# A change to a kernel

A Trainium2 kernel in raw Bass. Each change is traced through the code before it is run; then its result is given, and at the end why.

## The inputs

The reference program's inputs, by name, type and shape:

~~~text
x: float32 [6250, 256]
src: int32 [100000]
dst: int32 [100000]
edge_weight: float32 [100000]
L0_gnn_eps: float32 [1]
L0_gnn_W1: float32 [256, 256]
L0_gnn_b1: float32 [256]
L0_gnn_g1: float32 [256]
L0_gnn_be1: float32 [256]
L0_gnn_W2: float32 [256, 256]
L0_gnn_b2: float32 [256]
L0_gnn_g2: float32 [256]
L0_gnn_be2: float32 [256]
L0_ffn_Wr: float32 [256, 8]
L0_ffn_br: float32 [8]
L0_ffn_ln_g: float32 [8, 256]
L0_ffn_ln_b: float32 [8, 256]
L0_ffn_W1: float32 [8, 256, 1024]
L0_ffn_b1: float32 [8, 1024]
L0_ffn_W2: float32 [8, 1024, 256]
L0_ffn_b2: float32 [8, 256]
L1_gnn_c1_w1: float32 [256, 256]
L1_gnn_c1_b1: float32 [256]
L1_gnn_c1_w2: float32 [256, 256]
L1_gnn_c1_b2: float32 [256]
L1_gnn_c1_g: float32 [256]
L1_gnn_c1_b: float32 [256]
L1_gnn_bn1_g: float32 [256]
L1_gnn_bn1_b: float32 [256]
L1_gnn_c2_w1: float32 [256, 256]
L1_gnn_c2_b1: float32 [256]
L1_gnn_c2_w2: float32 [256, 256]
L1_gnn_c2_b2: float32 [256]
L1_gnn_c2_g: float32 [256]
L1_gnn_c2_b: float32 [256]
L1_gnn_bn2_g: float32 [256]
L1_gnn_bn2_b: float32 [256]
L1_ffn_sW1: float32 [256, 256]
L1_ffn_sb1: float32 [256]
L1_ffn_sW2: float32 [256, 128]
L1_ffn_sb2: float32 [128]
L1_ffn_sW3: float32 [128, 256]
L1_ffn_sb3: float32 [256]
L1_ffn_eW1: float32 [4, 256, 128]
L1_ffn_eb1: float32 [4, 128]
L1_ffn_eW2: float32 [4, 128, 64]
L1_ffn_eb2: float32 [4, 64]
L1_ffn_eW3: float32 [4, 64, 256]
L1_ffn_eb3: float32 [4, 256]
L1_ffn_gW: float32 [256, 4]
L1_ffn_gb: float32 [4]
~~~

## The kernel

This version passes the check below. Parts that the changes do not touch are left out, as marked.

~~~python
from contextlib import ExitStack
import numpy as np
import concourse.bass as bass
from concourse import mybir
F32 = mybir.dt.float32
I32 = mybir.dt.int32
I16 = mybir.dt.int16
BF16 = mybir.dt.bfloat16
ALU = mybir.AluOpType
ACT = mybir.ActivationFunctionType
AX = mybir.AxisListType
P = 128
N = 6250
D = 256
KD = D // P
NB = 50
FULL = N // P
REST = N - FULL * P
BLK = 2 * P
NJ = NB // 2
LAST = N - (NJ - 1) * BLK
EDGES = 100000
SRC, DST, WEIGHT = range(3)
EPT = 784
G = 4
NG = EPT // G
GE = G * P
GR = NG // 2
RING = 7
LEAD = 3
UN = 6
LR = RG = 3
# ... lines 33 to 41 left out
TOK = 256
MT = (2 * N - E8) // TOK + E8
SPARE = MT * TOK
TOKEN_ROWS = NB * P
COLS = SPARE // P
# ... lines 47 to 50 left out
def take(eng, sem, n=1):
    eng.wait_ge(sem, n)
    eng.sem_inc(sem, -n)
def chain(eng, ins, sem):
    ins.then_inc(sem, 1)
    take(eng, sem)
class Chip:
    pass
def stage(nc, fn, name):
    with ExitStack() as ctx:
        tag, used = f"{name}{nc.next_id()}", []
        def sb(what, shape, dt=F32):
            return ctx.enter_context(nc.sbuf_tensor(f"{tag}_{what}", shape, dt))
        def sem(what):
            used.append(nc.alloc_semaphore(f"{tag}_{what}"))
            return used[-1]
        with nc.Block() as block:
            fn(block, sb, sem)
        nc.clear_and_free_semaphores(used)
        nc.all_engine_barrier()
def flat(t):
    return t[:].rearrange("p a b -> p (a b)")
def carve(area, start, shape):
    size = int(np.prod(shape))
    v = area[:, start:start + size]
    if len(shape) == 2:
        v = v.rearrange("p (a b) -> p a b", b=shape[1])
    if len(shape) == 3:
        v = v.rearrange("p (a b c) -> p a b c", b=shape[1], c=shape[2])
    return v
# ... lines 81 to 87 left out
        order = (DST, SRC, WEIGHT)
# ... lines 89 to 91 left out
        at = 3 * size + ZERO
        turned = [af[0:GR, at + i * size:at + (i + 1) * size] for i in range(3)]
# ... lines 94 to 132 left out
        def _(act):
            act.wait_ge(edges_asked, 1)
            for lo in range(0, X_POOL, 8):
                load_x(act, lo, lo + 8, lo // 16)
            act.wait_ge(pads, 4)
            act.dma_start(c.X[0:REST, FULL, :], a["x"][FULL * P:N, :]).then_inc(c.x_in[3], 16)
# ... lines 139 to 162 left out
        def _(pe):
            pe.wait_ge(consts, 1)
            for n, i in enumerate(order):
                pe.wait_ge(floats, n + 1)
                for h in range(2):
                    for j in range(G):
                        mm = pe.transpose(c.ps[i * 2 + h][:, j * GR:(j + 1) * GR], by_lane(turned[i])[:, h, j, :],
                                          c.ident[0:GR, 0:GR])
                    mm.then_inc(list_turned, 1)
# ... lines 172 to 227 left out
def scattered_sum(nc, c, a):
# ... lines 229 to 231 left out
    def run(block, sb, sem):
        tf = flat(c.T)
        msg = carve(tf, 0, (LR * G, D))
        at = MSG + LR * GE // 2
# ... lines 236 to 256 left out
        go, done, mean_ready, centred = sem("go"), sem("done"), pair(sem, "mean_ready"), sem("centred")
# ... lines 258 to 373 left out
        def _(pe):
# ... lines 375 to 388 left out
            def now(i, h):
                s = h % 2
                lo, hi = tiles_of(mybir.EngineType.PE, i * UN + h)
# ... lines 392 to 404 left out
        def _(dve):
            tt, ts = dve.tensor_tensor, dve.tensor_scalar
            def lane_firsts(i, h):
# ... lines 408 to 411 left out
                for j in range(G):
                    ins = dve.scalar_tensor_tensor(same[r][:, j, :], lane[:, j * P:(j + 1) * P], c.edges[:, SRC, bass.ds(g * G + j, 1)],
# ... lines 414 to 419 left out
            def pick(g, s, key):
                take(dve, pick_free[s])
                for j in range(G):
                    ins = ts(picks[s][:, j, :], c.iota[:], key(j), c.edges[:, WEIGHT, bass.ds(g * G + j, 1)], ALU.is_equal, ALU.mult)
# ... lines 424 to 428 left out
            def now(i, h):
                g = i * UN + h
                lo, hi = tiles_of(mybir.EngineType.DVE, g)
# ... lines 432 to 443 left out
            def means(tiles, n):
# ... lines 445 to 447 left out
                dve.drain().then_inc(v, 1)
# ... lines 449 to 452 left out
            def statistics():
# ... lines 454 to 458 left out
                for t in late:
                    if t not in late_act:
                        ts(c.X[:, t, :], c.X[:, t, :], minus_mean[:, t:t + 1], None, ALU.add).then_inc(centred, 1)
                finish_stats(dve, go, done, c, v)
                dve.sem_inc(scaled, 1)
                dve.wait_ge(c.eps_in, 16)
                chain(dve, ts(c.eps[:], c.eps[:], 1.0, None, ALU.add), v)
                dve.wait_ge(par_turned, 2)
                dve.tensor_copy(c.pcol[:], c.ps[7][:, 0:2 * P]).then_inc(cols, 1)
            in_order(dve, ahead_of, now, statistics)
# ... lines 469 to 475 stand in the diff
    chain(dve, dve.tensor_tensor(st[:, :, 0], st[:, :, 1], st[:, :, 4], ALU.subtract), v)
    chain(dve, dve.scalar_tensor_tensor(st[:, :, 1], st[:, :, 0], 0.25, st[:, :, 0], ALU.mult, ALU.mult), v)
# ... lines 478 to 486 stand in the diff
        ins = act.activation(out[:, q, :], tile_at(c.X, t), ACT.Identity,
                             bias=c.shift[:, bass.ds(t, 1)], scale=c.rstd[:, bass.ds(t, 1)])
    return ins
def norm_tile(dve, out, c, t, scale):
    return dve.tensor_scalar(out, tile_at(c.X, t), c.mean[:, bass.ds(t, 1)], scale[:, bass.ds(t, 1)],
                             ALU.subtract, ALU.mult)
def root(act, go, done, x):
    take(act, go)
    act.sqrt(x[:], x[:]).then_inc(done, 1)
def segment_sum(nc, c, edges, take_from, add_to, ranges):
    def run(block, sb, sem):
        free = flat(c.T)
# ... lines 499 to 512 left out
        def _(pool):
            with pool.Fori(0, NG // RING):
                for h in range(RING):
                    take(pool, idx_ready[h])
                    for j in range(G):
                        pool.indirect_dma_start(msg[:, h * G + j, :], None, c.h_dram,
                                                bass.IndirectOffsetOnAxis(ap=idx[:, h, j:j + 1], axis=0)
                                                ).then_inc(landed[h], 16)
        @block.scalar
        def _(act):
# ... lines 523 to 526 left out
            def scale(q, h):
                act.wait_ge(landed[h], q * (16 * G) + 16 * G)
                for j in range(G):
                    m = msg[:, h * G + j, :]
                    ins = act.activation(m, m, ACT.Identity, scale=edge[:, h, WEIGHT, j:j + 1])
# ... lines 532 to 544 left out
        def _(pe):
            def products(h, s):
                take(pe, hot_ready[s])
                for j in range(G):
                    mm = pe.matmul(acc[s][:, 0:D], hot[:, s, j, :], msg[:, h * G + j, :],
                                   start=(j == 0), stop=(j == G - 1))
                mm.then_inc(summed[s], 1)
            with pe.Fori(0, NG // RING) as q:
                for h in range(RING):
                    take(pe, scaled[h])
                    products(h, h % 2)
                    lo, hi = node_tiles(mybir.EngineType.PE, q * RING + h)
# ... lines 557 to 560 left out
        def _(dve):
            def matrices(h, skip, s):
                cols = c.iota[:][:, None, :].to_broadcast([P, G, P])
                keys = edge[:, h, add_to, :][:, :, None].to_broadcast([P, G, P])
                if skip is None:
                    ins = dve.tensor_tensor(hot[:, s], cols, keys, ALU.is_equal)
                else:
                    ins = dve.scalar_tensor_tensor(hot[:, s], cols, c.first[:, bass.ds(skip, 1)], keys, ALU.add, ALU.is_equal)
                ins.then_inc(hot_ready[s], 1)
            def add(b, s):
                take(dve, summed[s])
                chain(dve, dve.tensor_tensor(tile_at(c.A, b), tile_at(c.A, b), acc[s][:, 0:D], ALU.add), v)
# ... lines 573 to 591 left out
def blocks(eng, body):
    with eng.Fori(0, NJ // 2) as q:
        body(q * 2, 0)
        body(q * 2 + 1, 1)
    body(NJ - 1, 0)
def ahead(eng, first, second):
    first(0)
    with eng.Fori(0, NJ // 2) as q:
        first(1)
        second(q * 2, 0)
        first(0)
        second(q * 2 + 1, 1)
    second(NJ - 1, 0)
# ... lines 605 to 616 left out
def pair(sem, name):
    return [sem(f"{name}{s}") for s in range(2)]
def cols_block(c, j):
    return c.T[:, :, bass.ds(j * BLK, BLK)]
def pcols(c, name, n=KD, skip=0):
    at = c.pat[name][0] + skip
    return c.pcol[:, at:at + n]
def turn_to_cols(pe, c, row, turn):
    for s in range(2):
        for k in range(KD):
            mm = pe.transpose(turn[:, k * BLK + s * P:k * BLK + (s + 1) * P], row[:, s, k * P:(k + 1) * P], c.ident[:])
    return mm
def store_cols(act, c, j, src, bias):
    for m in range(KD):
        ins = act.activation(c.T[:, m, bass.ds(j * BLK, BLK)], src[:, m * BLK:(m + 1) * BLK], ACT.Identity,
                             bias=bias[:, m:m + 1])
    return ins
def apply_affine(act, c, out, src, func):
    for m in range(KD):
        ins = act.activation(out[:, m, :], src[:, m, :], func, bias=c.affine[:, 1, m:m + 1], scale=c.affine[:, 0, m:m + 1])
    return ins
# ... lines 638 to 667 left out
        w, row = sb("w", [P, KD, D]), [sb(f"row{s}", [P, 2, D]) for s in range(2)]
# ... lines 669 to 671 left out
        turn, out = c.ps[0:2], c.ps[2:4]
        w_in, v, go, done, kept, stored = (sem(n) for n in ("w_in", "v", "go", "done", "kept", "stored"))
        row_ready, row_free = pair(sem, "row_ready"), pair(sem, "row_free")
        part_in, part_free = ([sem(f"{n}{r}") for r in range(RC)] for n in ("part_in", "part_free"))
        turned, in_t, prod, out_free = pair(sem, "turned"), sem("in_t"), pair(sem, "prod"), pair(sem, "out_free")
# ... lines 677 to 695 left out
            def copy(j):
                s = j % 2
                take(act, turned[s])
                act.sem_inc(row_free[s], 1)
                if j % CH == CH - 1:
                    act.sem_inc(part_free[j // CH % RC], 1)
                act.copy(cols_block(c, j), turn[s][:].rearrange("p (k n) -> p k n", k=KD)).then_inc(in_t, 1)
# ... lines 703 to 765 left out
def aggregate_product(nc, c, w_dram, bias, gamma, beta):
    def run(block, sb, sem):
        w, row = sb("w", [P, KD, D]), [sb(f"row{s}", [P, 2, D]) for s in range(2)]
        stats, agg = sb("stats", [P, KD, NJ, 6]), sb("agg", [P, KD, 2])
        turn, out = c.ps[0:2], c.ps[2:4]
        w_in, v, go, done, kept, stored = (sem(n) for n in ("w_in", "v", "go", "done", "kept", "stored"))
        row_ready, row_free = pair(sem, "row_ready"), pair(sem, "row_free")
        turned, in_t, prod, out_free = pair(sem, "turned"), sem("in_t"), pair(sem, "prod"), pair(sem, "out_free")
        @block.sync
        def _(sp):
            sp.dma_start(w[:], w_dram.rearrange("(k p) n -> p k n", p=P)).then_inc(w_in, 16)
            sp.wait_ge(w_in, 16)
        @block.gpsimd
        def _(pool):
            def rows(j, s):
                take(pool, row_free[s])
                pool.tensor_copy(row[s][:], c.A[:, bass.ds(j * 2, 2), :]).then_inc(row_ready[s], 1)
            blocks(pool, rows)
        @block.scalar
        def _(act):
            def store(j, s):
                take(act, prod[s])
                chain(act, store_cols(act, c, j, out[s], bias), kept)
                act.sem_inc(out_free[s], 1)
                act.sem_inc(stored, 1)
            blocks(act, store)
            root_affine(act, c, go, done)
        @block.tensor
        def _(pe):
            def turn_rows(s):
                take(pe, row_ready[s])
                turn_to_cols(pe, c, row[s], turn[s]).then_inc(turned[s], 1)
            def product(j, s):
                take(pe, in_t)
                take(pe, out_free[s])
                product_cols(pe, w, cols_block(c, j), out[s]).then_inc(prod[s], 1)
            pe.wait_ge(w_in, 16)
            ahead(pe, turn_rows, product)
        @block.vector
        def _(dve):
            def copy(j, s):
                take(dve, turned[s])
                dve.sem_inc(row_free[s], 1)
                dve.tensor_copy(cols_block(c, j), turn[s][:].rearrange("p (k n) -> p k n", k=KD)).then_inc(in_t, 1)
# ... lines 810 to 826 left out
def norm_product(nc, c, w_dram, bias, gamma, beta):
    def run(block, sb, sem):
# ... lines 829 to 831 left out
        w_in, v, go, done, stored = (sem(n) for n in ("w_in", "v", "go", "done", "stored"))
        normed, prod, out_free = sem("normed"), pair(sem, "prod"), pair(sem, "out_free")
        @block.sync
        def _(sp):
            sp.dma_start(w[:], w_dram.rearrange("(k p) n -> p k n", p=P)).then_inc(w_in, 16)
            sp.wait_ge(w_in, 16)
        @block.scalar
        def _(act):
            def norm(j, s):
                apply_affine(act, c, cols_block(c, j), cols_block(c, j), ACT.Relu).then_inc(normed, 1)
            blocks(act, norm)
            root_affine(act, c, go, done)
        @block.tensor
        def _(pe):
            def product(j, s):
                take(pe, normed)
                take(pe, out_free[s])
                product_cols(pe, w, cols_block(c, j), out[s]).then_inc(prod[s], 1)
            pe.wait_ge(w_in, 16)
            blocks(pe, product)
        @block.vector
        def _(dve):
            stat = stats_blocks(dve, c, stats, stored)
            def store(j, s, n=BLK):
                take(dve, prod[s])
                for m in range(KD):
                    ins = dve.tensor_scalar(c.T[:, m, bass.ds(j * BLK, BLK)], out[s][:, m * BLK:(m + 1) * BLK],
                                            bias[:, m:m + 1], None, ALU.add)
                ins.then_inc(stored, 1)
# ... lines 861 to 868 left out
            dve.drain().then_inc(v, 1)
# ... lines 870 to 872 left out
def norm_relu(nc, c, gamma, beta):
    def run(block, sb, sem):
        stats, agg = sb("stats", [P, KD, NJ, 6]), sb("agg", [P, KD, 2])
        v, go, done, stored = (sem(n) for n in ("v", "go", "done", "stored"))
        @block.scalar
        def _(act):
            with act.Fori(0, NJ) as j:
                apply_affine(act, c, cols_block(c, j), cols_block(c, j), ACT.Relu).then_inc(stored, 1)
            root_affine(act, c, go, done)
        @block.vector
        def _(dve):
            stat = stats_blocks(dve, c, stats, stored)
            with dve.Fori(0, NJ - 1) as j:
                stat(j, BLK)
# ... lines 887 to 941 stand in the diff
        col = [sb(f"col{s}", [P, KD, BLK]) for s in range(2)]
        row = [sb(f"row{s}", [P, 2, D]) for s in range(2)]
        rows = c.A
        turn, out = c.ps[0:2], c.ps[2:4]
        w_in, v, go, done, kept, stored = (sem(n) for n in ("w_in", "v", "go", "done", "kept", "stored"))
        h_out, stats_ready, row_free = sem("h_out"), sem("stats_ready"), pair(sem, "row_free")
        row_ready, turned, col_ready, col_free = (pair(sem, n) for n in ("row_ready", "turned", "col_ready", "col_free"))
        prod, out_free, added = pair(sem, "prod"), pair(sem, "out_free"), sem("added")
        @block.sync
        def _(sp):
            sp.dma_start(w[:], w_dram.rearrange("(k p) n -> p k n", p=P)).then_inc(w_in, 16)
            sp.dma_start(bias[:], b_dram[None, :].to_broadcast([P, D])).then_inc(w_in, 16)
            sp.wait_ge(w_in, 32)
            with sp.Fori(0, NJ) as j:
                take(sp, stored)
                sp.dma_start(c.h_dram[bass.ds(j * BLK, BLK), :].rearrange("(t p) d -> p t d", p=P),
                             rows[:, bass.ds(j * 2, 2), :]).then_inc(h_out, 16)
            sp.wait_ge(h_out, 16 * NJ)
        @block.scalar
        def _(act):
            if from_x:
                root(act, go, done, c.rstd)
                take(act, stats_ready)
                def norm(j, s):
                    take(act, row_free[s])
                    norm_block(act, c, row[s], j).then_inc(row_ready[s], 1)
            else:
                def norm(j, s):
                    take(act, col_free[s])
                    apply_affine(act, c, col[s], cols_block(c, j), ACT.Relu).then_inc(col_ready[s], 1)
            def relu(j, s):
                take(act, added)
                r = rows[:, bass.ds(j * 2, 2), :]
                act.activation(r, r, ACT.Relu).then_inc(stored, 1)
            two_ahead(act, norm, relu)
        @block.tensor
        def _(pe):
            def turn_rows(s):
                take(pe, row_ready[s])
                turn_to_cols(pe, c, row[s], turn[s]).then_inc(turned[s], 1)
            def product(j, s):
                take(pe, col_ready[s])
                take(pe, out_free[s])
                for q in range(2):
                    for k in range(KD):
                        mm = pe.matmul(out[s][:, q * D:(q + 1) * D], col[s][:, k, q * P:(q + 1) * P], w[:, k, :],
# ... lines 988 to 995 left out
        def _(dve):
            def copy(s):
                take(dve, turned[s])
                take(dve, col_free[s])
                dve.sem_inc(row_free[s], 1)
                dve.tensor_copy(col[s][:], turn[s][:].rearrange("p (k n) -> p k n", k=KD)).then_inc(col_ready[s], 1)
            def add(j, s):
                take(dve, prod[s])
                dve.sem_inc(col_free[s], 1)
                for q in range(2):
                    dve.tensor_tensor(tile_at(rows, j * 2 + q), out[s][:, q * D:(q + 1) * D], bias[:], ALU.add).then_inc(kept, 1)
                take(dve, kept, 2)
                dve.sem_inc(out_free[s], 1)
                dve.sem_inc(added, 1)
            for s in range(2):
                dve.sem_inc(col_free[s], 1)
                dve.sem_inc(out_free[s], 1)
            dve.wait_ge(w_in, 32)
            if from_x:
                finish_stats(dve, go, done, c, v)
                for s in range(2):
                    dve.sem_inc(row_free[s], 1)
                dve.sem_inc(stats_ready, 1)
                ahead(dve, copy, add)
            else:
                blocks(dve, add)
    stage(nc, run, "message_rows")
def bcast(ap, n):
# ... lines 1024 to 1048 stand in the diff
        idx = sb("idx", [P, NB, 2]) if moe else None
        idx_i, lane, column, value = (sb(n, [P, NB, 2], dt) if moe else None
                                      for n, dt in (("idx_i", I32), ("lane", F32), ("column", F32), ("value", F32)))
        slots = sb("slots", [P, COLS]) if moe else None
        lane_i, full, over = (sb(n, sh, dt) if moe else None
                              for n, sh, dt in (("lane_i", [P, NB, 2], I32), ("full", [P, COLS], F32), ("over", [P, COLS], F32)))
        row_of = sb("row_of", [P, NB]) if moe else None
        scale2, shift2 = (sb(n, [P, NB]) if moe else None for n in ("scale2", "shift2"))
# ... lines 1057 to 1063 left out
        def _(sp):
            sp.dma_start(wr[:], a[wr_name].rearrange("(k p) n -> p k n", p=P)).then_inc(w_in, 16)
            sp.dma_start(br[:], a[br_name][None, :].to_broadcast([P, ne])).then_inc(w_in, 16)
            sp.wait_ge(w_in, 32)
            if moe:
                tokens = c.xn_dram.rearrange("(p t) d -> p (t d)", t=NB)
                for q in range(NB // XC):
                    sp.wait_ge(x_ready, q + 1)
                    at = slice(q * XC * D, (q + 1) * XC * D)
                    sp.dma_start(tokens[:, at], flat(c.A)[:, at]).then_inc(x_out, 16)
                for k in range(2):
                    y = token_rows(c, k).rearrange("(p t) d -> p t d", t=NB)
                    sp.dma_start(y[REST:P, FULL:NB, :], c.A[REST:P, FULL:NB, :]).then_inc(x_out, 16)
                    sp.dma_start(y[0:REST, FULL + 1, :], c.A[0:REST, FULL + 1, :]).then_inc(x_out, 16)
# ... lines 1078 to 1084 left out
        def _(pool):
            pool.iota(eid, pattern=[[0, NB], [1, ne]], base=0, channel_multiplier=0,
                      allow_small_or_imprecise_dtypes=True).then_inc(iota_done, 1)
            if moe:
                pool.iota(tiles[:], pattern=[[1, COLS]], base=0, channel_multiplier=0,
                          allow_small_or_imprecise_dtypes=True).then_inc(iota_done, 1)
                pool.iota(row_of[:], pattern=[[1, NB]], base=SPARE, channel_multiplier=NB,
                          allow_small_or_imprecise_dtypes=True).then_inc(iota_done, 1)
                pool.iota(slots[:], pattern=[[P, COLS]], base=0, channel_multiplier=1,
                          allow_small_or_imprecise_dtypes=True).then_inc(iota_done, 1)
# ... lines 1095 to 1117 stand in the diff
                act.wait_ge(scale2_ready, 1)
                for t in range(NB):
                    ins = act.activation(c.A[:, t, :], c.X[:, t, :], ACT.Identity,
                                         bias=shift2[:, t:t + 1], scale=scale2[:, t:t + 1])
                    if t % XC == XC - 1:
                        ins.then_inc(x_ready, 1)
            else:
                take(act, exp_go)
                act.activation(q1, q1, ACT.Exp).then_inc(exp_done, 1)
# ... lines 1127 to 1144 stand in the diff
                pe.matmul(c.ps[5][:, 0:n3], c.ones[:], cand.rearrange("p t e -> p (t e)"), start=True, stop=True).then_inc(rank_done, 1)
                for q in range(n2 // HB):
                    r = q % HR
# ... lines 1148 to 1160 stand in the diff
                ts(scale2[:], scale2[:], EPS, None, ALU.add).then_inc(go, 1)
                take(dve, done)
                chain(dve, dve.reciprocal(scale2[:], scale2[:]), v)
# ... lines 1164 to 1193 stand in the diff
            chain(dve, dve.tensor_reduce(total, prob, AX.X, ALU.add), v)
            chain(dve, dve.reciprocal(total, total), v)
            chain(dve, tt(prob, prob, bcast(total, ne), ALU.mult), v)
            def choose(pick, p):
                chain(dve, dve.tensor_reduce(p, prob, AX.X, ALU.max), v)
                chain(dve, tt(cand, prob, bcast(p, ne), ALU.is_equal), v)
                chain(dve, dve.scalar_tensor_tensor(cand, cand, -BIG, eid, ALU.mult, ALU.add), v)
                chain(dve, dve.tensor_reduce(first, cand, AX.X, ALU.min), v)
# ... lines 1202 to 1210 left out
            else:
                chain(dve, tt(q1, p1, p1, ALU.subtract), v)
                tt(q2, p2, p1, ALU.subtract).then_inc(exp_go, 1)
# ... lines 1214 to 1231 left out
            here, there = cum, cum2
            step = 1
            while step < NB:
                chain(dve, dve.tensor_copy(there[:, 0:step, :], here[:, 0:step, :]), v)
                chain(dve, tt(there[:, step:NB, :], here[:, step:NB, :], here[:, 0:NB - step, :], ALU.add), v)
                here, there = there, here
# ... lines 1238 to 1263 left out
            for i in range(2):
                dve.scalar_tensor_tensor(value[:, :, i], row_of[:], float(i * TOKEN_ROWS), idx[:, :, i],
                                         ALU.add, ALU.subtract).then_inc(v, 1)
                dve.scalar_tensor_tensor(column[:, :, i], column[:, :, i], 1.0, real, ALU.add, ALU.mult).then_inc(v, 1)
            take(dve, v, 4)
            chain(dve, ts(column[:], column[:], -1.0, None, ALU.add), v)
            for q in range(n2 // HB):
# ... lines 1271 to 1273 left out
                tt(hot_slot[r], c.iota[:][:, None, :].to_broadcast([P, HB, P]), bcast(both(lane)[:, at], P), ALU.is_equal)
                for u in range(HB):
                    n = q * HB + u
                    ins = ts(hot_tile[r][:, u, :], tiles[:], both(column)[:, n:n + 1], both(value)[:, n:n + 1], ALU.is_equal, ALU.mult)
                ins.then_inc(hot_ready[r], 1)
            chain(dve, ts(tmp_t[:], tiles[:, 0:MT], end[:, 0:1], None, ALU.is_ge), v)
            for e in range(1, E8 - 1):
                chain(dve, dve.scalar_tensor_tensor(tmp_t[:], tiles[:, 0:MT], end[:, e:e + 1], tmp_t[:], ALU.is_ge, ALU.add), v)
# ... lines 1282 to 1288 stand in the diff
            chain(dve, ts(full[:], full[:], -float(SPARE), 0.0, ALU.add, ALU.max), v)
            chain(dve, tt(full[:], full[:], over[:], ALU.add), v)
            chain(dve, dve.tensor_copy(c.in_idx[:], full[:]), v)
    stage(nc, run, "router")
def expert_ffn(nc, c, a):
    SLOTS = SLOTS_FFN
    LOADS = 4 * 16
    last_step = lambda eng: eng.value_load(c.last_step[0:1, 0:1], min_val=STEPS_MIN - 1, max_val=MT // SLOTS - 1)
    def run(block, sb, sem):
# ... lines 1298 to 1309 left out
        turn, ph, py = c.ps[0], c.ps[1:3], c.ps[3:5]
        slots = lambda name: [sem(f"{name}{s}") for s in range(SLOTS)]
# ... lines 1312 to 1314 left out
        turned, xe_ready, h_ready, g_ready, y_read = (sem(n) for n in ("turned", "xe_ready", "h_ready", "g_ready", "y_read"))
# ... lines 1316 to 1357 left out
        def _(act):
            with act.Fori(0, last_step(act) + 1) as q:
                for s in range(SLOTS):
                    for k in range(KH):
                        take(act, h_ready)
                        if k == 0:
                            act.wait_ge(slot_in[s], q * LOADS + LOADS)
                        act.activation(hid[:, k, :], ph[k % 2][:, 0:TOK], ACT.Gelu,
                                       bias=par[s][:, 2 * KD + k:2 * KD + k + 1]).then_inc(g_ready, 1)
# ... lines 1367 to 1439 left out
def combine_message(nc, c, w_dram, b_dram):
    PARTS = ((0, 6), (6, 16), (16, 26), (26, 38), (38, 50))
# ... lines 1442 to 1445 left out
        col = [sb(f"col{s}", [P, KD, BLK]) for s in range(2)]
        row = [sb(f"row{s}", [P, 2, D]) for s in range(2)]
        turn, out = c.ps[0:2], c.ps[2:4]
        w_in, b_in, v, go, done, stored, h_out = (sem(n) for n in ("w_in", "b_in", "v", "go", "done", "stored", "h_out"))
        y_in, y_free, stats_ready = pair(sem, "y_in"), pair(sem, "y_free"), [sem(f"stats_ready{n}") for n in range(len(PARTS))]
        row_ready, turned, col_ready, row_free, col_free = (pair(sem, n) for n in ("row_ready", "turned", "col_ready", "row_free", "col_free"))
# ... lines 1452 to 1506 left out
            def turn_rows(j):
                s = j % 2
                take(pe, row_ready[s])
                turn_to_cols(pe, c, row[s], turn[s]).then_inc(turned[s], 1)
# ... lines 1511 to 1564 left out
def gated_mlp(nc, c, a, out_dram):
    def run(block, sb, sem):
        af = flat(c.A)
        _, (sw1, sw2, sw3, ew1, ew2, ew3, b3) = mlp_weights(c, a)
# ... lines 1569 to 1579 left out
        def _(sp):
            with sp.Fori(0, NJ - 1) as j:
                take(sp, stored)
                sp.dma_start(out_dram[bass.ds(j * BLK, BLK), :].rearrange("(t p) d -> p t d", p=P),
                             c.X[:, bass.ds(j * 2, 2), :]).then_inc(written, 16)
            take(sp, stored)
            sp.dma_start(out_dram[FULL * P:N, :], c.X[0:REST, FULL, :]).then_inc(written, 16)
            sp.wait_ge(written, 16 * NJ)
# ... lines 1588 to 1615 left out
        def _(pe):
# ... lines 1617 to 1640 left out
            def third(s, q):
# ... lines 1642 to 1647 left out
                for i in range(EN):
                    half = i % 2 * EH2
                    mm = pe.matmul(res_at(i), e2[s][half:half + EH2, i // 2, at], ew3[half:half + EH2, i // 2, :],
# ... lines 1651 to 1666 left out
            def add(t):
                x = tile_at(c.X, t)
                gate = lambda e: c.gate[:, bass.ds(t, 1), e:e + 1].rearrange("p t e -> p (t e)")
                take(dve, res_ready)
                chain(dve, dve.tensor_tensor(x, x, res_at(-1), ALU.add), v)
                for e in range(EN):
                    chain(dve, dve.scalar_tensor_tensor(x, res_at(e), gate(e), x, ALU.mult, ALU.add), v)
                dve.sem_inc(res_free, 1)
# ... lines 1675 to 1680 left out
def build(nc, a, out_dram):
    c = Chip()
    c.pat = {}
    at = 0
    for name, rows in (("L0_gnn_b1", 2), ("L0_gnn_g1", 2), ("L0_gnn_be1", 2), ("L0_gnn_b2", 2), ("L0_gnn_g2", 2),
                       ("L0_gnn_be2", 2), ("L1_gnn_c1_b2", 2), ("L1_gnn_c1_g", 2), ("L1_gnn_c1_b", 2),
                       ("L1_gnn_bn1_g", 2), ("L1_gnn_bn1_b", 2), ("L1_gnn_c2_b2", 2), ("L1_gnn_c2_g", 2),
                       ("L1_gnn_c2_b", 2), ("L1_gnn_bn2_g", 2), ("L1_gnn_bn2_b", 2), ("L1_ffn_sb1", 2),
                       ("L1_ffn_sb2", 1), ("L1_ffn_eb1", 4), ("L1_ffn_eb2", 2)):
# ... lines 1690 to 1692 left out
    for name, at, rows in (("L0_ffn_ln_g", P, KD * E8), ("L0_ffn_ln_b", P + KD * E8, KD * E8),
                           ("L0_ffn_b1", P + 2 * KD * E8, KH * E8)):
# ... lines 1695 to 1702 left out
    with ExitStack() as ctx:
        def sb(name, shape, dt=F32):
            return ctx.enter_context(nc.sbuf_tensor(name, shape, dt))
        c.X, c.A = sb("X", [P, NB, D]), sb("A", [P, NB, D])
# ... lines 1707 to 1709 left out
        c.ident, c.upper, c.ones = (sb(n, [P, P]) for n in ("ident", "upper", "ones"))
        c.node, c.mean, c.var, c.rstd, c.shift = (sb(n, [P, NB]) for n in ("node", "mean", "var", "rstd", "shift"))
# ... lines 1712 to 1721 left out
        c.gate, c.pick = sb("gate", [P, NB, 5]), sb("pick", [P, NB, 2])
        c.last_step = sb("last_step", [P, 1], I32)
        c.in_idx, c.out_idx, c.tile_expert = sb("in_idx", [P, COLS], I32), sb("out_idx", [P, COLS], I32), sb("tile_expert", [P, MT], I32)
        c.ps = [ctx.enter_context(nc.psum_tensor(f"bank{i}", [P, 512], F32)) for i in range(8)]
        col = lambda name: pcols(c, name)
        prepare(nc, c, a)
# ... lines 1728 to 1734 stand in the diff
        segment_sum(nc, c, c.edges, SRC, DST, c.dst_ranges)
        aggregate_product(nc, c, a["L1_gnn_c1_w2"], col("L1_gnn_c1_b2"), col("L1_gnn_c1_g"), col("L1_gnn_c1_b"))
        norm_relu(nc, c, col("L1_gnn_bn1_g"), col("L1_gnn_bn1_b"))
        message_rows(nc, c, a["L1_gnn_c2_w1"], a["L1_gnn_c2_b1"], from_x=False)
# ... lines 1739 to 1745 stand in the diff
    import concourse.bacc as _bacc
    from concourse.bass_utils import run_bass_kernel_spmd as _run
    nc = _bacc.Bacc("TRN2", target_bir_lowering=False, num_devices=1)
    arrays, args = {}, {}
    for name, value in inputs.items():
        v = np.ascontiguousarray(value)
        arrays[f"in_{name}"] = v
        args[name] = nc.dram_tensor(f"in_{name}", v.shape, mybir.dt.from_np(v.dtype), kind="ExternalInput").ap()
# ... lines 1754 to 1757 left out
~~~

## The check

Each version is built for the chip and then run in the instruction-level simulator with its race detector on. The run must end, and the outputs must be finite and agree with the reference within bounds. A version can fail by a data race, a semaphore race, a deadlock, NaN or inf, wrong values, a read of memory that it has not written, or a refusal by the build. The simulator fills memory that was never written with NaN and refuses most reads of bytes that still belong to an earlier tile. The race detector takes semaphore waits and drains, with what follows from them, as order. Queue order serves between TensorE's matmuls and transposes, except in the row-tile case below; on another engine it does not order a compute instruction's write after an earlier compute instruction's read, whatever the distance. It also counts as data races, when nothing orders them, two engines on one PSUM bank and 32-partition quadrant, reads included; two matmuls from different row tiles of one tiling mode into one bank and quadrant; and two Pool instructions in which different Q7 cores both read or both write the same 16 partitions, the cores being counted from each operand's start partition. A wait on an engine's compute instruction covers its earlier compute instructions. Most reads of SBUF or PSUM bytes last written under another tensor's name are refused, padding included.

## Change 1, to the kernel above

~~~diff
--- before.py
+++ after.py
@@ -469,7 +469,7 @@
     stage(nc, run, "scattered_sum")
 def stat_tile(dve, c, t):
     return dve.bn_stats(c.st[:, bass.ds(t, 1), :].rearrange("p a s -> p (a s)"), tile_at(c.X, t))
-def finish_stats(dve, act_go, act_done, c, v, at=slice(0, NB)):
+def begin_stats(dve, act_go, c, v, at):
     st, mean, var, rstd = c.st[:, at], c.mean[:, at], c.var[:, at], c.rstd[:, at]
     chain(dve, dve.tensor_tensor(mean, st[:, :, 1], st[:, :, 4], ALU.add), v)
     chain(dve, dve.tensor_scalar(mean, mean, 0.5, None, ALU.mult), v)
@@ -478,9 +478,14 @@
     chain(dve, dve.tensor_tensor(st[:, :, 2], st[:, :, 2], st[:, :, 5], ALU.add), v)
     chain(dve, dve.scalar_tensor_tensor(var, st[:, :, 2], 1.0 / D, st[:, :, 1], ALU.mult, ALU.add), v)
     dve.tensor_scalar(rstd, var, EPS, None, ALU.add).then_inc(act_go, 1)
+def finish_roots(dve, act_done, c, v, at):
+    rstd = c.rstd[:, at]
     take(dve, act_done)
     chain(dve, dve.reciprocal(rstd, rstd), v)
-    chain(dve, dve.scalar_tensor_tensor(c.shift[:, at], mean, -1.0, rstd, ALU.mult, ALU.mult), v)
+    chain(dve, dve.scalar_tensor_tensor(c.shift[:, at], c.mean[:, at], -1.0, rstd, ALU.mult, ALU.mult), v)
+def finish_stats(dve, act_go, act_done, c, v, at=slice(0, NB)):
+    begin_stats(dve, act_go, c, v, at)
+    finish_roots(dve, act_done, c, v, at)
 def norm_block(act, c, out, j):
     for q in range(2):
         t = j * 2 + q
@@ -887,55 +892,6 @@
             chain(dve, stat(NJ - 1, LAST), v)
             finish_affine(dve, c, stats, agg, gamma, beta, go, done, v)
     stage(nc, run, "norm_relu")
-def norm_to_rows(nc, c, residual):
-    def run(block, sb, sem):
-        col = [sb(f"col{s}", [P, KD, BLK]) for s in range(2)]
-        sum_ = [sb(f"sum{s}", [P, 2, D]) for s in range(2)]
-        turn = c.ps[0:2]
-        ready, free, turned, v = pair(sem, "ready"), pair(sem, "free"), pair(sem, "turned"), sem("v")
-        residual_ready = pair(sem, "residual_ready")
-        func = ACT.Identity if residual else ACT.Relu
-        @block.scalar
-        def _(act):
-            def norm(j, s):
-                take(act, free[s])
-                if residual:
-                    norm_block(act, c, sum_[s], j).then_inc(residual_ready[s], 1)
-                apply_affine(act, c, col[s], cols_block(c, j), func).then_inc(ready[s], 1)
-            blocks(act, norm)
-        @block.tensor
-        def _(pe):
-            def turn_cols(j, s):
-                take(pe, ready[s])
-                for q in range(2):
-                    for k in range(KD):
-                        mm = pe.transpose(turn[s][:, q * D + k * P:q * D + (k + 1) * P],
-                                          col[s][:, k, q * P:(q + 1) * P], c.ident[:])
-                mm.then_inc(turned[s], 1)
-            blocks(pe, turn_cols)
-        @block.vector
-        def _(dve):
-            for s in range(2):
-                dve.sem_inc(free[s], 1)
-            def add(j, s):
-                x = c.X[:, bass.ds(j * 2, 2), :]
-                h = turn[s][:].rearrange("p (t d) -> p t d", t=2)
-                if residual:
-                    take(dve, residual_ready[s])
-                    take(dve, turned[s])
-                    chain(dve, dve.tensor_tensor(sum_[s][:], sum_[s][:], h, ALU.add), v)
-                    chain(dve, dve.scalar_tensor_tensor(x, sum_[s][:], 0.0, x, ALU.max, ALU.add), v)
-                else:
-                    take(dve, turned[s])
-                    for q in range(2):
-                        dve.scalar_tensor_tensor(x[:, q, :], x[:, q, :], c.mean[:, bass.ds(j * 2 + q, 1)], h[:, q, :],
-                                                 ALU.add, ALU.add).then_inc(v, 1)
-                    take(dve, v, 2)
-                dve.sem_inc(free[s], 1)
-                for q in range(2):
-                    stat_tile(dve, c, j * 2 + q)
-            blocks(dve, add)
-    stage(nc, run, "norm_to_rows")
 def message_rows(nc, c, w_dram, b_dram, from_x):
     def run(block, sb, sem):
         w, bias = sb("w", [P, KD, D]), sb("bias", [P, D])
@@ -1024,25 +980,50 @@
     return ap[:, :, None].to_broadcast([ap.shape[0], ap.shape[1], n])
 def token_rows(c, k):
     return c.y2_dram[SPARE + k * TOKEN_ROWS:SPARE + (k + 1) * TOKEN_ROWS, :]
+ROW_PARTS = ((0, 6), (6, 16), (16, 26), (26, 38), (38, 50))
+def part_of_block(j):
+    return [lo <= j * 2 < hi for lo, hi in ROW_PARTS].index(True)
+def rows_in_parts():
+    blocks_of = [list(range(lo // 2, hi // 2)) for lo, hi in ROW_PARTS] + [[]]
+    order = [("rows", j) for j in blocks_of[0]] + [("sums", 0)]
+    for n in range(len(ROW_PARTS)):
+        here, later = blocks_of[n], blocks_of[n + 1]
+        order += [("rows", j) for j in later[:2]] + [("root", n)]
+        later = later[2:]
+        for u in range(max(len(here), len(later))):
+            order += [("turn", j) for j in here[u:u + 1]] + [("rows", j) for j in later[u:u + 1]]
+        if n + 1 < len(ROW_PARTS):
+            order.append(("sums", n + 1))
+    return order
 def router(nc, c, a, wr_name, br_name, ne, moe):
     HB, HR = 5, 3
     XC = 10
+    order = rows_in_parts()
+    turns = [j for kind, j in order if kind == "turn"]
     def run(block, sb, sem):
         wr, br = sb("wr", [P, KD, ne]), sb("br", [P, ne])
-        row = [sb(f"row{s}", [P, 2, D]) for s in range(2)]
         col = [sb(f"col{s}", [P, KD, BLK]) for s in range(2)]
+        sum_ = None if moe else [sb(f"sum{s}", [P, 2, D]) for s in range(2)]
+        lists = [carve(flat(c.A), 8400 + s * BLK, (BLK,))[0:ne] for s in range(2)]
+        row = [carve(flat(c.A), 9000 + s * 2 * D, (2, D)) for s in range(2)]
+        back = [carve(flat(c.A), 10100 + s * KD * BLK, (KD, BLK)) for s in range(2)]
         work = flat(c.T) if moe else flat(c.A)[:, NB * D // 2:]
         n3 = NB * ne
-        logit, prob, eid, cand, pick1, pick2 = (carve(work, i * n3, (NB, ne)) for i in range(6))
+        logit, prob, cand, pick1, pick2 = (carve(work, i * n3, (NB, ne)) for i in range(5))
+        eid = sb("eid", [P, NB, ne])[:]
         small = [carve(work, 6 * n3 + i * NB, (NB,)) for i in range(12)]
         top, total, p1, p2, first, q1, q2 = small[:7]
         tot, cum, cum2, pos = (carve(work, 3600 + i * n3, (NB, ne)) for i in range(4))
-        turn, lg = c.ps[0:2], c.ps[2:4]
+        turn, turn2, lg, logits = c.ps[0:2], c.ps[2:4], c.ps[4:6], c.ps[6]
         w_in, v, go, done, mlp_in = (sem(n) for n in ("w_in", "v", "go", "done", "mlp_in"))
-        row_ready, turned, col_ready, col_free, lg_ready = (pair(sem, n) for n in ("row_ready", "turned", "col_ready", "col_free", "lg_ready"))
-        iota_done, exp_go, exp_done, kept = (sem(n) for n in ("iota_done", "exp_go", "exp_done", "kept"))
+        cols_ready, cols_free, rows_turned, residual_ready = (pair(sem, n) for n in ("cols_ready", "cols_free", "rows_turned", "residual_ready"))
+        row_ready, row_free, turned, back_ready, back_free = (pair(sem, n) for n in ("row_ready", "row_free", "turned", "back_ready", "back_free"))
+        lg_ready, lg_free, list_ready, list_free = (pair(sem, n) for n in ("lg_ready", "lg_free", "list_ready", "list_free"))
+        rows_free, sum_free = pair(sem, "rows_free"), pair(sem, "sum_free")
+        normed_to, logits_done = sem("normed_to"), sem("logits_done")
+        in_cols = lambda j: back[j % 2] if moe else cols_block(c, j)
+        iota_done, exp_go, exp_done = (sem(n) for n in ("iota_done", "exp_go", "exp_done"))
         rank_go, rank_done = sem("rank_go"), sem("rank_done")
-        in_t, stats_ready, row_free = sem("in_t"), sem("stats_ready"), pair(sem, "row_free")
         n2 = NB * 2
         hot_slot = [carve(flat(c.T), 6400 + r * HB * (P + COLS), (HB, P)) for r in range(HR)]
         hot_tile = [carve(flat(c.T), 6400 + r * HB * (P + COLS) + HB * P, (HB, COLS)) for r in range(HR)]
@@ -1095,23 +1076,55 @@
                 pool.wait_ge(iota_done, 4)
             else:
                 pool.wait_ge(iota_done, 1)
+            for n, j in enumerate(turns):
+                s = n % 2
+                pool.wait_ge(normed_to, part_of_block(j) + 1)
+                if n >= 2:
+                    take(pool, row_free[s])
+                for q in range(2):
+                    t = j * 2 + q
+                    ins = pool.tensor_scalar(row[s][:, q, :], c.X[:, t, :], c.rstd[:, t:t + 1], c.shift[:, t:t + 1], ALU.mult, ALU.add)
+                ins.then_inc(row_ready[s], 1)
         @block.scalar
         def _(act):
-            root(act, go, done, c.rstd)
+            def cols_of(j):
+                s = j % 2
+                if j >= 2:
+                    take(act, cols_free[s])
+                if not moe:
+                    if j >= 2:
+                        take(act, sum_free[s])
+                    norm_block(act, c, sum_[s], j).then_inc(residual_ready[s], 1)
+                apply_affine(act, c, col[s], cols_block(c, j), ACT.Relu if moe else ACT.Identity).then_inc(cols_ready[s], 1)
+            def keep_list(n):
+                s = n % 2
+                take(act, lg_ready[s])
+                if n >= 2:
+                    take(act, list_free[s])
+                act.copy(lists[s], lg[s][0:ne, 0:BLK]).then_inc(list_ready[s], 1)
+                act.sem_inc(lg_free[s], 1)
+            def turn(n, j):
+                s = n % 2
+                take(act, turned[s])
+                act.sem_inc(row_free[s], 1)
+                if n >= 2:
+                    take(act, back_free[s])
+                act.copy(in_cols(j), turn2[s][:].rearrange("p (k n) -> p k n", k=KD)).then_inc(back_ready[s], 1)
+                if n >= 1:
+                    keep_list(n - 1)
+            n = 0
+            for kind, j in order:
+                if kind == "rows":
+                    cols_of(j)
+                elif kind == "root":
+                    lo, hi = ROW_PARTS[j]
+                    root(act, go, done, c.rstd[:, lo:hi])
+                elif kind == "turn":
+                    turn(n, j)
+                    n += 1
+            keep_list(NJ - 1)
             if moe:
                 root(act, go, done, scale2)
-            take(act, stats_ready)
-            def norm(j, s):
-                take(act, row_free[s])
-                norm_block(act, c, row[s], j).then_inc(row_ready[s], 1)
-            def to_t(j, s):
-                take(act, in_t)
-                chain(act, act.copy(cols_block(c, j), col[s][:]), kept)
-                act.sem_inc(col_free[s], 1)
-            if moe:
-                blocks(act, norm)
-            else:
-                two_ahead(act, norm, to_t)
             take(act, exp_go)
             act.activation(prob, logit, ACT.Exp).then_inc(exp_done, 1)
             if moe:
@@ -1127,18 +1140,51 @@
                 act.activation(q2, q2, ACT.Exp).then_inc(exp_done, 1)
         @block.tensor
         def _(pe):
-            def turn_rows(s):
-                take(pe, row_ready[s])
-                turn_to_cols(pe, c, row[s], turn[s]).then_inc(turned[s], 1)
-            def logits(j, s):
-                take(pe, col_ready[s])
+            def turn_cols(j):
+                s = j % 2
+                take(pe, cols_ready[s])
+                if j >= 2:
+                    take(pe, rows_free[s])
                 for q in range(2):
                     for k in range(KD):
-                        mm = pe.matmul(lg[s][:, q * ne:(q + 1) * ne], col[s][:, k, q * P:(q + 1) * P], wr[:, k, :],
-                                       start=(k == 0), stop=(k == KD - 1))
+                        mm = pe.transpose(turn[s][:, q * D + k * P:q * D + (k + 1) * P], col[s][:, k, q * P:(q + 1) * P], c.ident[:])
+                mm.then_inc(rows_turned[s], 1)
+                pe.sem_inc(cols_free[s], 1)
+            def logits_of(n):
+                s = n % 2
+                take(pe, back_ready[s])
+                if n >= 2:
+                    take(pe, lg_free[s])
+                for k in range(KD):
+                    mm = pe.matmul(lg[s][0:ne, 0:BLK], wr[:, k, :], in_cols(turns[n])[:, k, :], start=(k == 0), stop=(k == KD - 1))
                 mm.then_inc(lg_ready[s], 1)
+                pe.sem_inc(back_free[s], 1)
+            def lists_back(n):
+                s, j = n % 2, turns[n]
+                take(pe, list_ready[s])
+                for q in range(2):
+                    t = j * 2 + q
+                    mm = pe.transpose(logits[:, t * ne:(t + 1) * ne], lists[s][:, q * P:(q + 1) * P], c.ident[0:ne, 0:ne])
+                mm.then_inc(logits_done if n == NJ - 1 else list_free[s], 1)
+            def turn_rows(n):
+                s = n % 2
+                take(pe, row_ready[s])
+                if n >= 1:
+                    logits_of(n - 1)
+                turn_to_cols(pe, c, row[s], turn2[s]).then_inc(turned[s], 1)
+                if n >= 2:
+                    lists_back(n - 2)
             pe.wait_ge(w_in, 32)
-            ahead(pe, turn_rows, logits)
+            n = 0
+            for kind, j in order:
+                if kind == "rows":
+                    turn_cols(j)
+                elif kind == "turn":
+                    turn_rows(n)
+                    n += 1
+            logits_of(NJ - 1)
+            lists_back(NJ - 2)
+            lists_back(NJ - 1)
             if moe:
                 take(pe, rank_go)
                 pe.matmul(c.ps[4][:, 0:n3], c.upper[:], cand.rearrange("p t e -> p (t e)"), start=True, stop=True)
@@ -1148,13 +1194,42 @@
                     take(pe, hot_ready[r])
                     for u in range(HB):
                         n = q * HB + u
-                        mm = pe.matmul(c.ps[6][:, 0:COLS], hot_slot[r][:, u, :], hot_tile[r][:, u, :],
+                        mm = pe.matmul(c.ps[7][:, 0:COLS], hot_slot[r][:, u, :], hot_tile[r][:, u, :],
                                        start=(n == 0), stop=(n == n2 - 1))
                     mm.then_inc(listed[r] if q >= n2 // HB - HR else hot_free[r], 1)
         @block.vector
         def _(dve):
             tt, ts = dve.tensor_tensor, dve.tensor_scalar
-            finish_stats(dve, go, done, c, v)
+            def add(j):
+                s, x = j % 2, c.X[:, j * 2:j * 2 + 2, :]
+                h = turn[s][:].rearrange("p (t d) -> p t d", t=2)
+                if moe:
+                    take(dve, rows_turned[s])
+                    for q in range(2):
+                        dve.scalar_tensor_tensor(x[:, q, :], x[:, q, :], c.mean[:, j * 2 + q:j * 2 + q + 1], h[:, q, :],
+                                                 ALU.add, ALU.add).then_inc(v, 1)
+                    take(dve, v, 2)
+                    dve.sem_inc(rows_free[s], 1)
+                else:
+                    take(dve, residual_ready[s])
+                    take(dve, rows_turned[s])
+                    chain(dve, tt(sum_[s][:], sum_[s][:], h, ALU.add), v)
+                    dve.sem_inc(rows_free[s], 1)
+                    chain(dve, dve.scalar_tensor_tensor(x, sum_[s][:], 0.0, x, ALU.max, ALU.add), v)
+                    dve.sem_inc(sum_free[s], 1)
+                for q in range(2):
+                    stat_tile(dve, c, j * 2 + q)
+            dve.wait_ge(w_in, 32)
+            for kind, j in order:
+                if kind == "rows":
+                    add(j)
+                elif kind == "sums":
+                    dve.drain().then_inc(v, 1)
+                    take(dve, v)
+                    begin_stats(dve, go, c, v, slice(*ROW_PARTS[j]))
+                elif kind == "root":
+                    finish_roots(dve, done, c, v, slice(*ROW_PARTS[j]))
+                    dve.sem_inc(normed_to, 1)
             if moe:
                 chain(dve, tt(scale2[:], c.rstd[:], c.rstd[:], ALU.mult), v)
                 chain(dve, tt(scale2[:], scale2[:], c.var[:], ALU.mult), v)
@@ -1164,30 +1239,9 @@
                 chain(dve, tt(scale2[:], scale2[:], c.rstd[:], ALU.mult), v)
                 chain(dve, dve.scalar_tensor_tensor(shift2[:], c.mean[:], -1.0, scale2[:], ALU.mult, ALU.mult), v)
                 dve.sem_inc(scale2_ready, 1)
-            def copy(s):
-                take(dve, turned[s])
-                dve.sem_inc(row_free[s], 1)
-                if not moe:
-                    take(dve, col_free[s])
-                chain(dve, dve.tensor_copy(col[s][:], turn[s][:].rearrange("p (k n) -> p k n", k=KD)), v)
-                dve.sem_inc(col_ready[s], 1)
-                if not moe:
-                    dve.sem_inc(in_t, 1)
-            def read(j, s):
-                take(dve, lg_ready[s])
-                for q in range(2):
-                    tt(logit[:, bass.ds(j * 2 + q, 1), :].rearrange("p t e -> p (t e)"),
-                       lg[s][:, q * ne:(q + 1) * ne], br[:], ALU.add).then_inc(v, 1)
-                take(dve, v, 2)
-            if not moe:
-                for s in range(2):
-                    dve.sem_inc(col_free[s], 1)
-            for s in range(2):
-                dve.sem_inc(row_free[s], 1)
-            dve.sem_inc(stats_ready, 1)
-            dve.wait_ge(w_in, 32)
-            ahead(dve, copy, read)
             dve.wait_ge(iota_done, 4 if moe else 1)
+            take(dve, logits_done)
+            chain(dve, tt(logit, logits[:, 0:n3].rearrange("p (t e) -> p t e", e=ne), br[:][:, None, :].to_broadcast([P, NB, ne]), ALU.add), v)
             chain(dve, dve.tensor_reduce(top, logit, AX.X, ALU.max), v)
             tt(logit, logit, bcast(top, ne), ALU.subtract).then_inc(exp_go, 1)
             take(dve, exp_done)
@@ -1282,7 +1336,7 @@
             chain(dve, dve.tensor_copy(c.tile_expert[:], tmp_t[:]), v)
             for r in range(HR):
                 take(dve, listed[r])
-            chain(dve, dve.scalar_tensor_tensor(full[:], c.ps[6][:, 0:COLS], 0.25, slots[:], ALU.add, ALU.add), v)
+            chain(dve, dve.scalar_tensor_tensor(full[:], c.ps[7][:, 0:COLS], 0.25, slots[:], ALU.add, ALU.add), v)
             dve.tensor_copy(c.out_idx[:], full[:]).then_inc(v, 1)
             ts(over[:], full[:], float(SPARE + TOKEN_ROWS), -float(TOKEN_ROWS), ALU.is_ge, ALU.mult).then_inc(v, 1)
             take(dve, v, 2)
@@ -1728,7 +1782,6 @@
         scattered_sum(nc, c, a)
         summed_product(nc, c, a["L0_gnn_W1"], col("L0_gnn_b1"), col("L0_gnn_g1"), col("L0_gnn_be1"))
         norm_product(nc, c, a["L0_gnn_W2"], col("L0_gnn_b2"), col("L0_gnn_g2"), col("L0_gnn_be2"))
-        norm_to_rows(nc, c, residual=False)
         router(nc, c, a, "L0_ffn_Wr", "L0_ffn_br", E8, moe=True)
         expert_ffn(nc, c, a)
         combine_message(nc, c, a["L1_gnn_c1_w1"], a["L1_gnn_c1_b1"])
@@ -1739,7 +1792,6 @@
         segment_sum(nc, c, c.edges, SRC, DST, c.dst_ranges)
         aggregate_product(nc, c, a["L1_gnn_c2_w2"], col("L1_gnn_c2_b2"), col("L1_gnn_c2_g"), col("L1_gnn_c2_b"))
         norm_relu(nc, c, col("L1_gnn_bn2_g"), col("L1_gnn_bn2_b"))
-        norm_to_rows(nc, c, residual=True)
         router(nc, c, a, "L1_ffn_gW", "L1_ffn_gb", 4, moe=False)
         gated_mlp(nc, c, a, out_dram)
 def kernel(**inputs):
~~~

### Trace

1. Hunks in order.
- `finish_stats` is split into `begin_stats` and `finish_roots`, over slices of `c.st`, `c.mean`, `c.var`, `c.rstd`, `c.shift`.
- `norm_to_rows` is removed, with both of its calls.
- `ROW_PARTS`, `rows_in_parts` and new router buffers appear: `lists`, `row`, `back` in `c.A`; `eid` and `sum_` as tensors; banks 0-1 `turn`, 2-3 `turn2`, 4-5 `lg`, 6 `logits`; many semaphores.
- Pool gains the normalisation into `row`.
- Activation gains `cols_of`, `keep_list`, `turn`.
- PE gains `turn_cols`, `logits_of`, `lists_back`, `turn_rows`; the slot lists move to bank 7.
- DVE gains `add` and the partial statistics; `copy` and `read` go, and one bias add over `logits` replaces them.
- The read of bank 6 becomes bank 7.

2. Order list. Parts hold blocks 0-2, 3-7, 8-12, 13-18, 19-24. It starts rows 0,1,2, sums 0, rows 3,4, root 0, turn 0, rows 5, turn 1, rows 6, turn 2, rows 7, sums 1. In the middle: rows 13,14, root 2, turn 8, rows 15. It ends sums 4, root 4, turns 19-24. Turns run 0..24, so `turns[n]` is n and the parities agree. Each sums comes after all rows of its part.

3. Does splitting the statistics damage `c.mean`, which the first router's `add` reads? `begin_stats` writes only `[lo:hi]`, after `dve.drain().then_inc(v, 1)` and its take; adds in flight later use other columns. In the second router, `norm_block` reads old `rstd` and `shift`; `take(dve, residual_ready[s])` for every block of the part precedes the overwrite. Closed.

4. Deadlock around root 0? DVE runs adds 0-2, increments `go`, runs adds 3 and 4, then takes `done`. Activation produces columns 0-4, then takes `go`. PE has done column turns 0-4 and waits for `row_ready[0]`, which Pool gives after `normed_to` reaches 1. Activation's `turn(0)` needs `turned[0]` from that PE step, then supplies columns 5. PE `turn_rows(1)` takes `back_ready[0]`, already given. At `turn_rows(2)`, `list_ready[0]` comes from `keep_list(0)` inside `turn(1)`. At the end, `logits_of(24)` takes the copy of `turn(24)`, `keep_list(24)` takes its `lg_ready`, and `lists_back(24)` raises `logits_done`. No cycle.

5. PSUM. `logits` uses 50*8*4 = 1600 bytes of bank 6, and DVE reads it after `take(dve, logits_done)`. `lg[s]` is 256 columns on partitions 0:8. Every writer of bank 6 in the logit phase is a K = 8 transpose from partition 0, so one row tile. Bank `turn[s]` is rewritten after `rows_free[s]`, which DVE raises after `take(dve, v, 2)` or a chain, when its reads are complete. Closed for these.

6. `c.A` carves: lists 8400-8912, rows 9000-10024, back 10100-11124, below 12800 and disjoint. In the second router the work area ends at 6400 + 1200 + 600 = 8200. The loads behind `mlp_in` are left out. In the first router, xn overwrites them only after `scale2_ready`, and Activation has by then taken `exp_go`, which follows `logits_done`. `eid` is no longer in `c.T`, so the early iota does not touch live columns. Pool operands all start at partition 0 and lie in SBUF.

7. The new free increments on PE and Activation. Three follow an instruction with no completion wait between:
- `mm.then_inc(rows_turned[s], 1)` then `pe.sem_inc(cols_free[s], 1)`
- `mm.then_inc(lg_ready[s], 1)` then `pe.sem_inc(back_free[s], 1)`
- `act.copy(...).then_inc(list_ready[s], 1)` then `act.sem_inc(lg_free[s], 1)`

The Trainium skill (PSUM — Partial Sum Buffer) puts semaphore operations among sequencer-only instructions, which wait only for earlier instructions to be dispatched, and says a trailing increment is no completion signal. Does another wait cover each reuse?

8. `lg_free`: `logits_of(n+2)` runs inside `turn_rows(n+3)`. `lists_back(n)` ran in `turn_rows(n+2)` and took `list_ready[s]`, which the reading copy itself raised. Closed. `back_free`: Activation's `turn(n)` writes `back[s]`; `turn(n-1)` ran `keep_list(n-2)`, which took `lg_ready[s]` from the last matmul reading it. Closed.

9. `cols_free`, second router: `cols_of(2)` also takes `sum_free[0]`. DVE raises it after `take(dve, rows_turned[0])`, the completion of the transposes that read `col[0]`. Closed there.

10. `cols_free`, first router (`moe=True`): `sum_free` is skipped. Block 0: Activation writes `col[0]`, and PE issues four transposes reading it, the last raising `rows_turned[0]`. The sequencer then runs `pe.sem_inc(cols_free[0], 1)`, possibly while they are in flight. `cols_of(2)` does `take(act, cols_free[s])` and `apply_affine(act, c, col[s], ...)` overwrites `col[0]`. Activation has taken nothing else by then: `go` first comes at root 0, after columns 0-4. The completion `rows_turned[0]` goes to DVE, whose `rows_free[0]` goes to PE before block 2's transposes, not to Activation before its write.

11. Could PE's state at the increment carry completion? For block 2, PE has taken `rows_free[0]`, proving block 0's transposes complete, but the increment it sends guards block 2's own. Later, `cols_of(15)` reuses `col[1]` after block 13; `turn(8)` came between, and PE's `turned[0]` for turn 8 is an instruction completion issued after block 13's turn, so it covers that one. Blocks 2, 3 and 4 in the prologue have no such cover: the reuses of `col[0]`, `col[1]`, `col[0]` rest on `cols_free` alone. The surrounding code mostly completes work before a bare increment, as in the removed `chain(act, act.copy(...), kept)` before `act.sem_inc(col_free[s], 1)`.

12. Space: the first router drops `row` (4096 bytes) and adds `eid` (1600); the second swaps `row` for `sum_` of the same size and adds `eid` (800). Growth is small.

13. Weighing: numerics, banks and semaphore counts close. The finding is an unordered overwrite of `col[0]` by Activation against PE's transpose reads in the first router, from block 2 on. Some doubt remains over whether the detector credits a bare PE increment with the instructions before it. The forecast is a data race on `col`.

Verdict before the run: it fails with a data race (chance of passing: 35 in 100).

### Result

The version failed with a data race.

~~~text
RaceCondition: Single-core race (core 0)
WRITE(router6076_col0) without proper synchronization with prior op READ(router6076_col0) which is PE instruction #2575, but this WRITE is only synchronized with PE instructions through #2574.
Prior Instruction I-6693 :  PE Matmult out=[dt.float32@bank0_set:[[512, 128], [1, 128]]] in=[dt.float32@ident_set:[[128, 128], [1, 128]], dt.float32@router6076_col0_set:[[512, 128], [1, 128]]] start_tensor_calc=True stop_tensor_calc=True is_transpose=True tile_size=(128, 128) tile_position=(0, 0) 
Current Instruction I-6234 : ACT Activation out=[dt.float32@router6076_col0_set:[[512, 128], [1, 256]]] in=[dt.float32@T_set+512:[[12800, 128], [1, 256]], dt.float32@affine_set+2:[[4, 128], [1, 1]], dt.float32@affine_set:[[4, 128], [1, 1]], 0] func=ActivationFunctionType.Relu 
~~~

## Trying a fix

Step 10 found this fault, in the prologue reuses of step 11. ACT I-6234, a Relu, writes `router6076_col0`; PE I-6693, instruction #2575, reads it, and the order reaches only #2574. `cols_free` needs a raise that follows the completion in `rows_turned`; DVE already takes that.

~~~diff
--- before.py
+++ after.py
@@ -1150,5 +1150,4 @@
                         mm = pe.transpose(turn[s][:, q * D + k * P:q * D + (k + 1) * P], col[s][:, k, q * P:(q + 1) * P], c.ident[:])
                 mm.then_inc(rows_turned[s], 1)
-                pe.sem_inc(cols_free[s], 1)
             def logits_of(n):
                 s = n % 2
@@ -1206,4 +1205,5 @@
                 if moe:
                     take(dve, rows_turned[s])
+                    dve.sem_inc(cols_free[s], 1)
                     for q in range(2):
                         dve.scalar_tensor_tensor(x[:, q, :], x[:, q, :], c.mean[:, j * 2 + q:j * 2 + q + 1], h[:, q, :],
@@ -1214,4 +1214,5 @@
                     take(dve, residual_ready[s])
                     take(dve, rows_turned[s])
+                    dve.sem_inc(cols_free[s], 1)
                     chain(dve, tt(sum_[s][:], sum_[s][:], h, ALU.add), v)
                     dve.sem_inc(rows_free[s], 1)
~~~

Activation's overwrite of `col[s]` now follows DVE's wait on the last transpose that reads it, in both routers. Counts stay one raise per block. `cols_of(j)` now needs `add(j - 2)`, which stands earlier in the shared order, so no cycle arises. `back_free` and `lg_free` are bare too, but the waits of step 8 cover their buffers. The main risk is a second fault that this one hid, likeliest around the left-out loads into `c.A`. Chance of passing: 77 in 100.

The patched version passed the check.

The run confirms that the reported race is gone, and the check finds no second fault behind it; the patched version was not run on a chip. The patch cures the fault. It gives up some overlap: in the first router Activation's refill of `col[s]` now waits until DVE reaches `add(j - 2)`. The forecast's risk about loads into `c.A` was a guess at left-out lines.

## Why change 1 failed

The deciding rule is the Trainium skill's (PSUM — Partial Sum Buffer): sequencer instructions wait only for earlier engine instructions to be dispatched, so a trailing increment is no completion signal. The removed `norm_to_rows` was safe: DVE took `turned[s]` before `dve.sem_inc(free[s], 1)`. By the skill a chip is exposed too: Activation may overwrite `col[0]` while transposes still read it (not run on a chip).

The trace in hindsight. Steps 10 and 11 decided it. Two steps misstate a number. Step 5: "Every writer of bank 6 in the logit phase is a K = 8 transpose"; the second router passes `ne` as 4, so K is 4 and `lg[s]` lies on partitions 0:4 there; its one-row-tile finding stands. Step 6: "the work area ends at 6400 + 1200 + 600 = 8200" leaves out `tot`, `cum`, `cum2` and `pos`, carved up to 6400 + 3600 + 4 × 200 = 10800 across `row`; the printed use of `cum` and `cum2` comes after `take(dve, logits_done)`, when `row` has been read. Step 11 rightly names blocks 2, 3 and 4 but misses one more: block 9 reuses `col[1]` after block 7, and Activation's last PE completion is from turn 2, issued before block 7's turn. Step 8 holds against the code: other completions cover `lg_free` and `back_free`, and the patched version passed with both left bare. The first result settles step 13's doubt whether a bare PE increment counts. Step 6 rests partly on left-out lines (`mlp_in`), as does the value of `E8`.

To carry over. When a buffer's release moves to a bare `sem_inc` behind the engine instructions that read it, check for a completion-raised wait before the next write on every branch and every trip; here the `moe` branch lacked the `sum_free` that covered the other.
